# Selective state-space mixer and two-expert routed feed-forward layer with adaptive modulation

A Trainium2 kernel in raw Bass, and a series of changes to it. Each change is traced through the code, then its result is given.

The first half runs four batches through normalisation, convolution, a state scan and an output product, and the sync queue stores each batch's residual rows to `out`. Tokens are then placed in expert order into 17 subtiles of 128 rows, and `assign_units` groups the subtiles into five units and gives each unit an expert (the last unit may take both) and a start row. The second half loops over eight hidden blocks of 256. In each block the scalar engine and Pool (for block 0 the vector engine in place of Pool) split the weights into `Whi` and `Wlo` by block parity, the tensor engine runs `fc` and `proj` per unit, and the scalar and vector engines form the activation, and the vector engine sums `yP` into `acc`. At the end gated rows are added to `out` by indirect DMA; counted semaphores order all engines.

## The inputs

The reference program's inputs, by name, type and shape:

~~~text
L0_attn_x: float32 [4, 512, 512]
L0_attn_Wxproj: float32 [257, 512]
L0_attn_Winproj: float32 [128, 512]
L0_attn_Woutproj: float32 [512, 128]
L0_attn_conv_w: float32 [512, 1, 4]
L0_attn_conv_b: float32 [512]
L0_attn_A_log: float32 [128]
L0_attn_D: float32 [512]
L0_ffn_w_router: float32 [2, 512]
L0_ffn_w_fc: float32 [2, 2048, 512]
L0_ffn_w_proj: float32 [2, 512, 2048]
L0_c: float32 [4, 512]
L0_wmod: float32 [512, 3072]
~~~

## The kernel

This version passes the check below. Parts that the changes do not touch are left out, as marked.

~~~python
import concourse.bass as bass
from concourse import mybir
import numpy as np
from contextlib import ExitStack
F32 = mybir.dt.float32
F32R = mybir.dt.float32r
I32 = mybir.dt.int32
U32 = mybir.dt.uint32
ALU = mybir.AluOpType
ACT = mybir.ActivationFunctionType
P = 128
NB = 4
L = 512
DM = 512
S = 128
TAPS = 4
PAD = TAPS - 1
HID = 2048
NE = 2
TOK = NB * L
KT = DM // P
TJ = L // P
UNITS = (3, 4, 4, 4, 2)
NU = len(UNITS)
FIRST = (0, 3, 7, 11, 15)
NSUB = sum(UNITS)
WIDE = max(UNITS)
ROWS = NSUB * P
HB = 256
NHB = HID // HB
HM = HB // P
CH = 8
META = 4
XRING = 3
EPS = 1e-5
NO_TOKEN = 2 * TOK - 1
class Steps:
    def __init__(self, eng, sem):
        self.eng, self.sem, self.n = eng, sem, 0
    def mark(self, ins):
        ins.then_inc(self.sem, 1)
        self.n += 1
        return self.n
    def settle(self):
        self.eng.wait_ge(self.sem, self.n)
    def link(self, ins):
        self.mark(ins)
        self.settle()
def wait(eng, sem, count):
    if isinstance(count, int) and count <= 0:
        return
    eng.wait_ge(sem, count)
def build(nc, x, cT, wmod, wx, win, wout, conv_w, conv_b, A_log, Dvec, w_router, wffn, out):
    with ExitStack() as ctx:
        base = (nc.sbuf_base + 63) // 64 * 64
        def at(name, shape, dt, offset):
            return nc.alloc_sbuf_tensor_at(name, shape, dt, offset=base + offset)
        def sem(name):
            return ctx.enter_context(nc.semaphore(name))
        def psum(name):
            return ctx.enter_context(nc.psum_tensor(name, [P, 512], F32))
        CHB = CH * 512 * 4
# ... lines 63 to 65 left out
        XSB = KT * ROWS * 4
        o_acc = o_xs + 2 * XSB
        AB = HM * WIDE * P * 4
# ... lines 69 to 72 left out
        Wlo = at("Wlo", [P, 2, CH, 512], F32R, o_wlo)
        XSfull = at("XSfull", [P, KT, ROWS], F32, o_xs)
        XSlo = at("XSlo", [P, KT, ROWS], F32R, o_xs)
        XShi = at("XShi", [P, KT, ROWS], F32R, o_xs + XSB)
        acc = at("acc", [P, NSUB, DM], F32, o_acc)
        ahi = at("ahi", [P, HM, WIDE * P], F32R, o_a)
        a_full = at("a_full", [P, HM, WIDE * P], F32, o_a + AB)
        alo = at("alo", [P, HM, WIDE * P], F32R, o_a + AB)
        twice_h = at("twice_h", [P, HM, WIDE * P], F32, o_a + 2 * AB)
        EARLY = CHB // (DM * 4)
        gb_row = [at(f"gb_row{n}", [P, DM], F32, (o_raw if n < 2 * EARLY else o_wlo - 2 * CHB) + n * DM * 4) for n in range(NSUB)]
        ZB = TJ * DM * 4
        res = at("res", [P, 2, TJ, DM], F32, o_whi + CHB)
        z = [at(f"z{b}", [P, TJ, DM], F32, o) for b, o in enumerate((o_wlo + CHB, o_wlo + CHB + ZB, o_raw, o_raw + ZB))]
        bc = at("bc", [P, NB, DM], F32, o_wlo + CHB)
        z2 = at("z2", [P, TJ, DM], F32, o_wlo + CHB + ZB)
        cur = [o_xs + XSB]
        limit = [o_const]
        def take(name, shape, dt=F32):
            o = cur[0]
            cur[0] += (int(np.prod(shape[1:])) * 4 + 31) // 32 * 32
            assert cur[0] <= limit[0], (name, cur[0] - limit[0])
            return at(name, shape, dt, o)
# ... lines 96 to 183 left out
        reach = const("reach", [P, NU])
        behind = const("behind", [P, NU])
        taken = const("taken", [P, NU])
        ends = const("ends", [P, NU])
        startf = const("startf", [P, NU])
        startI = const("startI", [P, NU], I32)
        pickI = const("pickI", [P, NU + 1], I32)
        meta = const("meta", [P, 2, TJ, META])
        sorted_meta = const("sorted_meta", [P, NSUB, META])
        bank = [psum(f"bank{i}") for i in range(8)]
        pT = bank[0:2]
        pB, pC, pD, pX = bank[2:6]
        pO = bank[6:8]
        hP = (bank[0:2], bank[2:4])
        yP = bank[4:8]
        ga_dram = nc.dram_tensor("ga_rows", [NB, DM], F32, kind="Internal").ap()
        gb_dram = nc.dram_tensor("gb_rows", [NB, DM], F32, kind="Internal").ap()
        wd_dram = nc.dram_tensor("router_rows", [NB, DM], F32, kind="Internal").ap()
        meta_dram = nc.dram_tensor("sorted_rows", [ROWS, META], F32, kind="Internal").ap()
        s_c = sem("c_landed")
        s_wm = [sem(f"wmod_landed{i}") for i in range(6)]
        s_small = sem("small_landed")
        s_wt = sem("mixer_weights_landed")
        s_wr = sem("router_landed")
        s_gbc = sem("ga_broadcast_landed")
        s_bc = sem("router_rows_landed")
        s_md = sem("mod_stored")
        s_x = [sem(f"x_landed{b}") for b in range(NB)]
        s_raw = [sem("raw_fc_landed"), sem("raw_proj_landed")]
        s_mt = sem("sorted_meta_landed")
        s_x2o = [sem(f"residuals_stored{b}") for b in range(NB)]
        s_sc2 = [sem(f"meta_scattered{i}") for i in range(2)]
        SC2_TOTAL = (16 * (NB // 2 * TJ + 1), 16 * NB // 2 * TJ)
        s_gr = [sem(f"gb_row_landed{n}") for n in range(NSUB)]
        s_out = sem("out_scattered")
        s_pass = sem("waits_passed")
        s_const = sem("pool_consts")
        s_dconst = sem("dve_consts")
        s_sil = sem("silu_exp_done")
        s_silu = sem("silu_ready")
        s_cols = sem("mod_columns_ready")
        s_mm = sem("mod_row_done")
        s_wdb = sem("delta_weights_ready")
        s_Dga = sem("D_ga_ready")
# ... lines 228 to 299 left out
        NBLK = NB * TJ
        FROM_BACK = ROWS - P
        out_bank = (pO[0], pO[1], pX, pB)
        ORDER = (1, 2, 3, 0)
# ... lines 304 to 308 left out
        def _(sp):
            def load_wmod(n, row):
                sp.dma_start(wm[n][:, :, :], wmod[row]).then_inc(s_wm[n], 16)
            def load_x(b):
                wait(sp, s_x2, TJ * (b - XRING + 1))
                sp.dma_start(x_in[:, b % XRING], x[b]).then_inc(s_x[b], 16)
            sp.dma_start(c_sb[:, :], cT).then_inc(s_c, 16)
            load_x(0)
# ... lines 317 to 329 left out
            def store_rows(dram, n):
                sp.wait_ge(s_row, n + 1)
                for k in range(KT):
                    sp.dma_start(dram[:, P * k:P * k + P], rowT[NB * k:NB * k + NB, n, :]).then_inc(s_md, 16)
# ... lines 334 to 336 left out
                sp.dma_start(ga_bc[:, b, :], ga_dram[b].partition_broadcast(P)).then_inc(s_gbc, 16)
            store_rows(wd_dram, 1)
            sp.wait_ge(s_md, 128)
            sp.wait_ge(s_zT, KT)
            for b in range(NB):
                sp.dma_start(bc[:, b, :], wd_dram[b].partition_broadcast(P)).then_inc(s_bc, 16)
            load_x(3)
            def store_residuals(b):
                sp.wait_ge(s_x2, TJ * (b + 1))
                sp.dma_start(out[L * b:L * b + L].rearrange("(j p) d -> p j d", p=P), res[:, b % 2]).then_inc(s_x2o[b], 16)
            def load_raw(hb, i):
                sp.dma_start(raw[:, 4 * i:4 * i + 4], wffn[hb, :, 4 * i:4 * i + 4]).then_inc(s_raw[i], 16)
            store_residuals(0)
            sp.wait_ge(s_zT, KT * 3)
            load_raw(0, 0)
            store_rows(gb_dram, 2)
            store_residuals(1)
            sp.wait_ge(s_zT, KT * 4)
            load_raw(0, 1)
# ... lines 356 to 365 left out
            for i in range(2):
                sp.wait_ge(s_sc2[i], SC2_TOTAL[i])
            for u in range(NU):
                sp.dma_start(sorted_meta[:, FIRST[u]:FIRST[u] + UNITS[u], :],
                             meta_dram[bass.ds(start_row[u], P * UNITS[u]), :].rearrange("(s p) c -> p s c", p=P)).then_inc(s_mt, 16)
            with sp.Fori(2, NHB) as hb:
                for i in range(2):
                    sp.wait_ge(s_whi, CH * (hb - 1) + 4 * i + 4)
                    sp.wait_ge(s_wlo, CH * (hb - 1) + 4 * i + 4)
                    sp.dma_start(raw[:, 4 * i:4 * i + 4], wffn[hb, :, 4 * i:4 * i + 4]).then_inc(s_raw[i], 16)
        @block.gpsimd
        def _(pool):
# ... lines 378 to 381 left out
            pool.memset(gap[:, :], 0.0).then_inc(s_const, 1)
            pool.iota(colidx[:, :].bitcast(I32), pattern=[[1, P]], base=0, channel_multiplier=0).then_inc(s_const, 1)
            pool.wait_ge(s_const, 6)
            pool.affine_select(out=ident[:, :], in_=ident[:, :], compare_op=ALU.not_equal, fill=1.0, base=0,
                               pattern=[[-1, P]], channel_multiplier=1).then_inc(s_const, 1)
            pool.affine_select(out=before[:, :], in_=before[:, :], compare_op=ALU.is_gt, fill=0.0, base=0,
                               pattern=[[1, P]], channel_multiplier=-1).then_inc(s_const, 1)
            pool.iota(gap[:, 1:2].bitcast(I32), pattern=[[0, 1]], base=NO_TOKEN,
                      channel_multiplier=0).then_inc(s_const, 1)
            pool.memset(meta[:, :, :, :], 0.0).then_inc(s_pad, 1)
            for u in range(NU):
                left = NSUB - FIRST[u] - UNITS[u]
                pool.memset(width[:, u:u + 1], float(UNITS[u])).then_inc(s_vec, 1)
                pool.memset(reach[:, u:u + 1], float(UNITS[u] + left)).then_inc(s_vec, 1)
                pool.memset(behind[:, u:u + 1], float(P * left)).then_inc(s_vec, 1)
            pool.wait_ge(s_const, 9)
            pool.wait_ge(s_pad, 1)
            def low(hb, c):
                pool.wait_ge(s_whi, CH * hb + c + 1)
                pool.tensor_tensor(Wlo[:, hb % 2, c, :], raw[:, c, :], Whi[:, hb % 2, c, :].bitcast(F32),
                                   ALU.subtract).then_inc(s_wlo, 1)
            for b in range(NB):
                wait(pool, s_sc2[b % 2], 16 * TJ * (b // 2))
                pool.tensor_copy(meta[:, b % 2, :, 1:3].bitcast(I32), tokbat[:, TJ * b:TJ * b + TJ, :]).then_inc(s_tid, 1)
                pool.wait_ge(s_pos, b + 1)
                pool.wait_ge(s_tw, b + 1)
                pool.wait_ge(s_tid, b + 1)
                for j in range(TJ):
                    pool.indirect_dma_start(out=meta_dram, out_offset=bass.IndirectOffsetOnAxis(ap=posI[:, b % 2, j:j + 1], axis=0),
                                            in_=meta[:, b % 2, j, :], in_offset=None).then_inc(s_sc2[b % 2], 16)
            pool.wait_ge(s_n0, 1)
            pool.indirect_dma_start(out=meta_dram, out_offset=bass.IndirectOffsetOnAxis(ap=gapI[:, 0:1], axis=0),
                                    in_=gap[:, :], in_offset=None).then_inc(s_sc2[0], 16)
            with pool.Fori(1, NHB) as hb:
                with pool.Fori(0, CH) as c:
                    low(hb, c)
            def gather_gb(n):
                pool.indirect_dma_start(out=gb_row[n][:, :], out_offset=None, in_=gb_dram,
                                        in_offset=bass.IndirectOffsetOnAxis(
                                            ap=sorted_meta[:, n, 2:3].bitcast(I32), axis=0)).then_inc(s_gr[n], 16)
            pool.wait_ge(s_md, 192)
            pool.wait_ge(s_mt, 16 * NU)
            pool.wait_ge(s_whi, CH * NHB)
            pool.wait_ge(s_wlo, CH * NHB)
            for n in range(EARLY):
                gather_gb(n)
            pool.wait_ge(s_yy, NSUB * (NHB - 1))
            for n in range(EARLY, NSUB):
                gather_gb(n)
            for b in range(NB):
                pool.wait_ge(s_x2o[b], 16)
            for n in range(NSUB):
                pool.wait_ge(s_or, n + 1)
                pool.indirect_dma_start(out=out, out_offset=bass.IndirectOffsetOnAxis(ap=sorted_meta[:, n, 1:2].bitcast(I32), axis=0),
                                        in_=acc[:, n, :], in_offset=None, bounds_check=TOK - 1, oob_is_err=False,
                                        compute_op=ALU.add).then_inc(s_out, 16)
            pool.wait_ge(s_out, 16 * NSUB)
        @block.scalar
        def _(act):
            def guess1(b):
                act.wait_ge(s_zz, b + 1)
                act.activation(lnv[:, :], ve[:, :], ACT.Ln).then_inc(s_l0, 1)
                act.wait_ge(s_l0, b + 1)
                act.activation(r0[:, :], lnv[:, :], ACT.Exp, scale=-0.5).then_inc(s_r0, 1)
            def normalize1(b):
# ... lines 447 to 459 left out
            def last_tap(b):
                wait(act, s_y, TJ * (b - 1))
                for k in range(KT):
                    act.wait_ge(s_hT, KT * b + k + 1)
                    act.activation(xc[:, b % 2, k, :], hT[b % 2][:, k, PAD:PAD + L], ACT.Identity,
                                   bias=cb[:, k:k + 1], scale=cw[:, k, PAD:TAPS]).then_inc(s_y0, 1)
# ... lines 466 to 472 left out
            def log_part(b):
                act.wait_ge(s_w1, 2 * b + 2)
                act.activation(lw[:, :], w1[:, :], ACT.Ln).then_inc(s_lw, 1)
            def decay(b):
                act.wait_ge(s_dl, b + 1)
                act.activation(dA[:, :], delta[:, :], ACT.Exp, scale=Acol[:, 0:1]).then_inc(s_dA, 1)
            def guess2(b):
                act.wait_ge(s_ve2, b + 1)
                act.activation(lnv2[:, :], ve2[:, :], ACT.Ln).then_inc(s_l2, 1)
                act.wait_ge(s_l2, b + 1)
                act.activation(r02[:, :], lnv2[:, :], ACT.Exp, scale=-0.5).then_inc(s_r2, 1)
# ... lines 484 to 491 left out
            def margin_exp(b):
                act.wait_ge(s_al, b + 1)
                act.activation(eal[:, :], al[:, :], ACT.Exp, scale=-1.0).then_inc(s_ea, 1)
            def diagonals(b):
                wait(act, s_y, TJ * (b - 1))
                for k in range(KT):
                    act.activation(diag[:, b % 2, k, :], ident[:, :], ACT.Identity, scale=Dga[:, k, b:b + 1]).then_inc(s_diag, 1)
            def split(hb, c):
                act.activation(Whi[:, hb % 2, c, :], raw[:, c, :], ACT.Copy).then_inc(s_whi, 1)
            def place(b):
# ... lines 502 to 507 left out
                for j in range(TJ):
# ... lines 509 to 516 left out
                    if b < NB - 1:
                        act.wait_ge(s_e0, KT * (n + 1))
                        act.activation(XSfull[:, :, bass.ds(first[j] + (FROM_BACK - P * n), P)],
                                       XSfull[:, :, bass.ds(first[j], P)], ACT.Copy).then_inc(s_e1, 1)
            act.preload_act_table_set("natural_log_exp_and_others")
            act.wait_ge(s_c, 16)
# ... lines 523 to 542 left out
            for b in range(NB):
# ... lines 544 to 547 left out
                if b == NB - 1:
                    for c in range(CH):
                        act.wait_ge(s_raw[c // 4], 16)
                        split(0, c)
                if b > 0:
# ... lines 553 to 572 left out
            def high_rows(u):
                for k in range(KT):
                    act.activation(XShi[:, k, bass.ds(start_row[u], P * UNITS[u])], XSfull[:, k, bass.ds(start_row[u], P * UNITS[u])],
                                   ACT.Copy).then_inc(s_xhi, 1)
            def job(par, hb, u, between=()):
                i, w = NU * hb + u, P * UNITS[u]
                for m in range(HM):
                    act.wait_ge(s_h[m], i + 1)
                    wait(act, s_af[m], i)
                    act.activation(twice_h[:, m, 0:w], hP[(par + u) % 2][m][:, 0:w], ACT.Relu).then_inc(s_relu[m], 1)
                for n in between:
                    high_rows(n)
                for m in range(HM):
                    act.wait_ge(s_q2[m], i + 1)
                    if m < HM - 1:
                        wait(act, s_au, i)
                    else:
                        wait(act, s_yy, NSUB * hb + FIRST[u])
                    act.activation(ahi[:, m, 0:w], twice_h[:, m, 0:w], ACT.Square, scale=0.5).then_inc(s_ah[m], 1)
                    act.activation(a_full[:, m, 0:w], twice_h[:, m, 0:w], ACT.Square, scale=0.5).then_inc(s_af[m], 1)
            def split_two(par, hb, u):
                act.wait_ge(s_raw[(u - 1) // 2], 16 * (hb + 1))
                for c in (2 * u - 2, 2 * u - 1):
                    act.activation(Whi[:, 1 - par, c, :], raw[:, c, :], ACT.Copy).then_inc(s_whi, 1)
            high_rows(0)
            high_rows(1)
            for u in range(NU):
                job(0, 0, u, (u + 2,) if u + 2 < NU else ())
                if u == 1:
                    for b in range(NB):
                        act.wait_ge(s_x2o[b], 16)
                if u > 0:
                    split_two(0, 1, u)
            def block_of_units(par, hb):
                job(par, hb, 0)
                act.wait_ge(s_yy, NSUB * hb)
                for u in range(1, NU):
                    job(par, hb, u)
                    split_two(par, hb + 1, u)
            with act.Fori(0, NHB // 2 - 1) as pair:
                block_of_units(1, 2 * pair + 1)
                block_of_units(0, 2 * pair + 2)
            for u in range(NU):
                job(1, NHB - 1, u)
        @block.tensor
        def _(pe):
            def mod_columns(r):
                pe.wait_ge(s_wm[r], 16)
                if r in (2, 3):
                    pe.wait_ge(s_cols, r if r == 3 else 1)
                for m in range(KT):
                    for k in range(KT):
# ... lines 625 to 628 left out
            def turn_columns(n, src):
                o = P * (n + 1)
                pe.transpose(turn_bank[n][0:KT * NB, o:o + P], src.rearrange("p k b -> p (k b)"), ident[:, :]).then_inc(s_tr, 1)
# ... lines 632 to 649 left out
            def delta_product(b):
                wait(pe, s_dl, b)
                for k in range(KT):
                    pe.wait_ge(s_hT, KT * b + k + 1)
                    mm = pe.matmul(pD[:, :], wdb[:, k, :], hT[b % 2][:, k, PAD:PAD + L], start=(k == 0), stop=(k == KT - 1))
                mm.then_inc(s_pd, 1)
            def C_product(b):
                wait(pe, s_hm, b)
                for k in range(KT):
                    mm = pe.matmul(pC[:, :], wx_sb[:, k, S:2 * S], hT[b % 2][:, k, PAD:PAD + L],
                                   start=(k == 0), stop=(k == KT - 1))
                mm.then_inc(s_pb, 1)
            def B_product(b):
                wait(pe, s_x2, TJ * b)
                for k in range(KT):
                    mm = pe.matmul(pB[:, :], wx_sb[:, k, 0:S], hT[b % 2][:, k, PAD:PAD + L],
                                   start=(k == 0), stop=(k == KT - 1))
                mm.then_inc(s_pb, 1)
            def state_product(b):
                for k in range(KT):
                    pe.wait_ge(s_cv, KT * b + k + 1)
                    mm = pe.matmul(pX[:, :], win_sb[:, k, :], xc[:, b % 2, k, :], start=(k == 0), stop=(k == KT - 1))
                mm.then_inc(s_px, 1)
            def skip_product(b, j):
# ... lines 674 to 677 left out
                if j == 1:
                    wait(pe, s_x2, TJ * b)
                    if b == 0:
                        pe.wait_ge(s_row, 2)
# ... lines 682 to 689 left out
            def state_output(b, j):
                pe.matmul(out_bank[j][:, :], hs[:, P * j:P * j + P], woutg[b][:, :], start=False, stop=True).then_inc(s_y, 1)
            def prefix(b):
                pe.wait_ge(s_m1, b + 1)
                pe.wait_ge(s_x2, TJ * (b + 1))
                pe.matmul(pO[0][:, 0:TJ], before[:, :], m1[:, :], start=True, stop=True).then_inc(s_pf, 1)
                pe.matmul(pO[0][:, TJ:2 * TJ], ones[:, :], m1[:, :], start=True, stop=True).then_inc(s_pf, 1)
# ... lines 697 to 767 left out
            PARTS = ((0, 0), (0, 1), (1, 0))
            W, XS, A = (Whi, Wlo), (XShi, XSlo), (ahi, alo)
            def fc(par, hb, u, landing=False):
                i, w = NU * hb + u, P * UNITS[u]
                def body(pieces):
                    for m in range(HM):
                        for c0, c1, e in pieces:
                            n = 0
                            for k in range(KT):
                                if landing and m == 0:
                                    pe.wait_ge(s_xhi, k + 1)
                                    pe.wait_ge(s_xlo, k + 1)
                                for wp, xp in PARTS:
                                    o = HB * (k % 2) + P * m
                                    mm = pe.matmul(hP[(par + u) % 2][m][:, c0:c1], W[wp][:, par, 2 * e + k // 2, o:o + P],
                                                   XS[xp][:, k, bass.ds(start_row[u] + c0, c1 - c0)],
                                                   start=(n == 0), stop=(n == 3 * KT - 1))
                                    n += 1
                        mm.then_inc(s_h[m], 1)
                for m in range(HM):
                    wait(pe, s_q2[m], i - 1)
                with pe.If(pick[u] > 0):
                    body(((0, w, 1),))
                with pe.Else():
                    if u < NU - 1:
                        body(((0, w, 0),))
                    else:
                        with pe.If(pick[NU] > 0):
                            body(((0, P, 0), (P, 2 * P, 1)))
                        with pe.Else():
                            body(((0, w, 0),))
            def proj(par, hb, u):
                i = NU * hb + u
                def body(experts):
                    for m in range(HM):
                        for s in range(UNITS[u]):
                            for n, (ap, wp) in enumerate(PARTS):
                                mm = pe.matmul(yP[s][:, :], A[ap][:, m, P * s:P * s + P], W[wp][:, par, 4 + 2 * experts[s] + m, :],
                                               start=(m == 0 and n == 0), stop=(m == HM - 1 and n == 2))
                            if m == HM - 1:
                                mm.then_inc(s_yy, 1)
                        if m < HM - 1:
                            mm.then_inc(s_au, 1)
                wait(pe, s_yu, NSUB * hb + FIRST[u])
                for m in range(HM):
                    pe.wait_ge(s_al2[m], i + 1)
                with pe.If(pick[u] > 0):
                    body([1] * UNITS[u])
                with pe.Else():
                    if u < NU - 1:
                        body([0] * UNITS[u])
                    else:
                        with pe.If(pick[NU] > 0):
                            body([0, 1])
                        with pe.Else():
                            body([0, 0])
            def fc_weights_ready(hb):
                pe.wait_ge(s_whi, CH * hb + CH // 2)
                pe.wait_ge(s_wlo, CH * hb + CH // 2)
            def proj_weights_ready(hb):
                pe.wait_ge(s_whi, CH * (hb + 1))
                pe.wait_ge(s_wlo, CH * (hb + 1))
            def rest_of_block(par, hb, last=False):
                fc(par, hb, 1)
                proj_weights_ready(hb)
                proj(par, hb, 0)
                for u in range(2, NU):
                    fc(par, hb, u)
                    proj(par, hb, u - 1)
                if not last:
                    fc_weights_ready(hb + 1)
                    fc(1 - par, hb + 1, 0)
                proj(par, hb, NU - 1)
# ... lines 841 to 847 left out
                    pe.wait_ge(s_xlo, KT * (u + 1))
                fc(0, 0, u, landing=(u == 0))
                if u == 0:
                    proj_weights_ready(0)
                if u > 0:
                    proj(0, 0, u - 1)
            fc_weights_ready(1)
            fc(1, 1, 0)
            proj(0, 0, NU - 1)
            with pe.Fori(0, NHB // 2 - 1) as pair:
                rest_of_block(1, 2 * pair + 1)
                rest_of_block(0, 2 * pair + 2)
            rest_of_block(1, NHB - 1, last=True)
        @block.vector
        def _(dve):
            own = Steps(dve, s_dve)
            def stats(rows, stt, mvt, vet, done):
                if rows is not None:
                    for j in range(TJ):
                        own.mark(dve.bn_stats(stt[:, j, :], rows(j)))
                own.settle()
# ... lines 869 to 871 left out
                own.settle()
                dve.tensor_scalar(vet[:, :], mvt[:, :, 1], EPS, None, ALU.add).then_inc(done, 1)
            def newton(vet, guess, tmp, rst, mvt, nmt, ready):
                own.link(dve.tensor_tensor(tmp[:, :], guess[:, :], guess[:, :], ALU.mult))
                own.link(dve.tensor_tensor(tmp[:, :], tmp[:, :], vet[:, :], ALU.mult))
                own.link(dve.tensor_scalar(tmp[:, :], tmp[:, :], -0.5, 1.5, ALU.mult, ALU.add))
                own.link(dve.tensor_tensor(rst[:, :], guess[:, :], tmp[:, :], ALU.mult))
                dve.scalar_tensor_tensor(nmt[:, :], mvt[:, :, 0], -1.0, rst[:, :], ALU.mult, ALU.mult).then_inc(ready, 1)
            def stats1(b):
                dve.wait_ge(s_x[b], 16)
                wait(dve, s_rs, b)
                stats(lambda j: x_in[:, b % XRING, j, :], st, mv, ve, s_zz)
            def newton1(b):
                dve.wait_ge(s_r0, b + 1)
                dve.wait_ge(s_zz, b + 1)
                wait(dve, s_z, TJ * b)
                newton(ve, r0, tt, rs, mv, nm, s_rs)
# ... lines 889 to 900 left out
            def softplus_residue(b):
                dve.wait_ge(s_u, b + 1)
                dve.tensor_scalar(w1[:, :], eabs[:, :], 1.0, None, ALU.add).then_inc(s_w1, 1)
                dve.wait_ge(s_w1, 2 * b + 1)
                own.link(dve.scalar_tensor_tensor(eabs[:, :], w1[:, :], -1.0, eabs[:, :], ALU.add, ALU.subtract))
                dve.sem_inc(s_w1, 1)
            def softplus(b):
                dve.wait_ge(s_lw, b + 1)
                own.link(dve.tensor_tensor(lw[:, :], lw[:, :], eabs[:, :], ALU.subtract))
                dve.scalar_tensor_tensor(delta[:, :], pD[:, :], 0.0, lw[:, :], ALU.max, ALU.add).then_inc(s_dl, 1)
# ... lines 911 to 916 left out
                dve.wait_ge(s_bu, b + 1)
                dve.wait_ge(s_dA, b + 1)
                wait(dve, s_y, TJ * b)
                own.link(dve.tensor_tensor_scan(hs[:, :], dA[:, :], Bu[:, :], 0.0, ALU.mult, ALU.add))
                dve.tensor_tensor(hs[:, :], hs[:, :], pC[:, :], ALU.mult).then_inc(s_hm, 1)
            def residual(b, n):
                j = ORDER[n]
                dve.wait_ge(s_y, TJ * b + n + 1)
                if n == 0:
                    if b >= 2:
                        dve.wait_ge(s_x2o[b - 2], 16)
                dve.tensor_tensor(res[:, b % 2, j, :], out_bank[j][:, :], x_in[:, b % XRING, j, :], ALU.add).then_inc(s_x2, 1)
            def row_stats2(b, n):
                j = ORDER[n]
                dve.wait_ge(s_x2, TJ * b + n + 1)
                if n == 0:
                    wait(dve, s_rs2, b)
                own.mark(dve.bn_stats(st2[:, j, :], res[:, b % 2, j, :]))
            def stats2(b):
                stats(None, st2, mv2, ve2, s_ve2)
            def newton2(b):
                dve.wait_ge(s_r2, b + 1)
                dve.wait_ge(s_ve2, b + 1)
                wait(dve, s_z2, TJ * b)
                newton(ve2, r02, tt2, rs2, mv2, nm2, s_rs2)
            def margin_products(b):
                if b == 0:
                    dve.wait_ge(s_bc, 16 * NB)
                for j in range(TJ):
                    dve.wait_ge(s_x2, TJ * (b + 1))
                    wait(dve, s_q, TJ * b + j)
                    dve.tensor_tensor_reduce(junk[:, :], res[:, b % 2, j, :], bc[:, b, :], 1.0, 0.0, ALU.mult, ALU.add,
                                             q[:, j:j + 1]).then_inc(s_q, 1)
            def margins(b):
# ... lines 951 to 956 left out
                wait(dve, s_pf, 2 * b)
                dve.tensor_scalar(m1[:, :], lg[:, :], 0.0, None, ALU.is_gt).then_inc(s_m1, 1)
                dve.scalar_tensor_tensor(al[:, :], lg[:, :], -1.0, lg[:, :], ALU.mult, ALU.max).then_inc(s_al, 1)
            def candidates(b):
                dve.wait_ge(s_m1, b + 1)
                own.link(dve.tensor_tensor(pos[:, :], m1[:, :], back[:, TJ * b:TJ * b + TJ], ALU.mult))
                own.mark(dve.tensor_tensor(pos[:, :], pos[:, :], tokF[:, TJ * b:TJ * b + TJ], ALU.add))
                own.mark(dve.tensor_scalar(cand[:, :], m1[:, :], pback[:, 0:1], tokF[:, 0:1], ALU.mult, ALU.add))
            def ranks(b):
# ... lines 966 to 971 left out
                wait(dve, s_e0, KT * TJ * (b - 1))
                dve.tensor_tensor(offI[:, b % 2, :], blkF[:, TJ * b:TJ * b + TJ], excl[:, :], ALU.subtract).then_inc(s_off, 1)
                own.link(dve.tensor_tensor(rank[:, :], excl[:, :], pO[0][:, 0:TJ], ALU.add))
                dve.sem_inc(s_rk, 1)
            def permutations(b):
                wait(dve, s_pz, TJ * b)
                for j in range(TJ):
                    dve.tensor_scalar(perm[:, j, :], colidx[:, :], place_col[:, j:j + 1], None, ALU.is_equal).then_inc(s_pm, 1)
            def positions(b):
                wait(dve, s_sc2[b % 2], 16 * TJ * (b // 2))
                dve.tensor_tensor(posI[:, b % 2, :], pos[:, :], rank[:, :], ALU.subtract).then_inc(s_pos, 1)
            def top_weight(b):
                dve.wait_ge(s_ea, b + 1)
                own.link(dve.tensor_scalar(den[:, :], eal[:, :], 1.0, None, ALU.add))
                dve.wait_ge(s_pad, 1)
                dve.reciprocal(meta[:, b % 2, :, 0:1], den[:, :].rearrange("p (j o) -> p j o", o=1)).then_inc(s_tw, 1)
            def mod_columns(r, n, one):
                o = KT * NB * (r + 1)
                dve.wait_ge(s_mm, r + 1)
                return dve.tensor_scalar(cols[:, n, :, :].rearrange("p k b -> p (k b)"), mod_bank[r][:, o:o + KT * NB], one, None, ALU.add)
            def assign_units():
                dve.wait_ge(s_vec, 3 * NU)
                own.link(dve.tensor_scalar(n0f[:, :], run[:, :], -1.0, float(TOK), ALU.mult, ALU.add))
                own.link(dve.tensor_scalar(begun[:, :], blkF[:, :], n0f[:, 0:1], None, ALU.is_lt))
                level = begun[:, :].rearrange("p (a f) -> p a f", f=4)
                own.mark(dve.tensor_reduce(total[:, 0:1], begun[:, :], mybir.AxisListType.X, ALU.add))
                own.link(dve.tensor_tensor(over[:, :], level[:, 1:4, 0], level[:, 1:4, 1], ALU.subtract))
                own.link(dve.tensor_tensor(front[:, 1:4], level[:, 0:3, 3], over[:, :], ALU.subtract))
                own.link(dve.tensor_reduce(total[:, 1:2], front[:, 1:4], mybir.AxisListType.X, ALU.add))
                own.link(dve.scalar_tensor_tensor(rest[:, 0:1], total[:, 1:2], -4.0, total[:, 0:1], ALU.mult, ALU.add))
                own.link(dve.tensor_scalar(front[:, 0:1], rest[:, 0:1], 3.0, None, ALU.is_ge))
                own.link(dve.scalar_tensor_tensor(rest[:, 1:2], front[:, 0:1], -3.0, rest[:, 0:1], ALU.mult, ALU.add))
                own.mark(dve.tensor_scalar(front[:, 4:5], rest[:, 1:2], 1.0, None, ALU.is_ge))
                own.link(dve.tensor_scalar(front[:, 5:6], rest[:, 1:2], 2.0, None, ALU.is_ge))
                dve.tensor_scalar(pickI[:, :], front[:, :], -2.0, 2.0, ALU.mult, ALU.add).then_inc(s_unit, 1)
                own.mark(dve.tensor_tensor(startf[:, :], front[:, 0:NU], reach[:, :], ALU.mult))
                own.link(dve.tensor_tensor(taken[:, :], front[:, 0:NU], width[:, :], ALU.mult))
                own.link(dve.tensor_tensor_scan(ends[:, :], ones[:, 0:NU], taken[:, :], 0.0, ALU.mult, ALU.add))
                own.link(dve.tensor_tensor(startf[:, :], ends[:, :], startf[:, :], ALU.subtract))
                own.link(dve.scalar_tensor_tensor(startf[:, :], startf[:, :], float(P), behind[:, :], ALU.mult, ALU.add))
                dve.tensor_copy(startI[:, :], startf[:, :]).then_inc(s_unit, 1)
                dve.wait_ge(s_unit, 2)
            def clamp(n, signal):
                g = cols[:, n, :, :].rearrange("p k b -> p (k b)")
                own.mark(dve.tensor_scalar(sign[:, :], g, 0.0, 2.0, ALU.is_ge, ALU.mult))
                own.link(dve.scalar_tensor_tensor(size[:, :], g, -1.0, g, ALU.mult, ALU.max))
                own.link(dve.tensor_scalar(size[:, :], size[:, :], 0.25, None, ALU.max))
                dve.scalar_tensor_tensor(g, sign[:, :], -1.0, size[:, :], ALU.add, ALU.mult).then_inc(signal, 1)
            def turned_rows(n):
                o = P * (n + 1)
                dve.wait_ge(s_tr, n + 1)
                dve.tensor_copy(rowT[:, n, :], turn_bank[n][0:KT * NB, o:o + P]).then_inc(s_row, 1)
            def router_columns(n, src):
                for k in range(KT):
                    dve.tensor_scalar(wdcol[:, n, k, :], cols[:, src, k, :], wdiff[:, k:k + 1], None, ALU.mult).then_inc(s_wd, 1)
            def out_weights(b):
                dve.wait_ge(s_gbc, 16 * NB)
                dve.tensor_tensor(woutg[b][:, :], wout_sb[:, :], ga_bc[:, b, :], ALU.mult).then_inc(s_wg, 1)
            def lows(cs):
                for c in cs:
                    dve.wait_ge(s_whi, c + 1)
                    dve.tensor_tensor(Wlo[:, 0, c, :], raw[:, c, :], Whi[:, 0, c, :].bitcast(F32), ALU.subtract).then_inc(s_wlo, 1)
            own.mark(dve.memset(ones[:, :], 1.0))
            own.mark(dve.memset(run[:, :], 0.0))
# ... lines 1036 to 1051 left out
            dve.wait_ge(s_A, 1)
            dve.tensor_scalar(Acol[:, :], Acol[:, :], -1.0, None, ALU.mult).then_inc(s_An, 1)
            dve.wait_ge(s_wt, 48)
            for k in range(KT):
# ... lines 1056 to 1067 left out
            for k in range(KT):
                dve.tensor_scalar(Dga[:, k, :], cols[:, 2, k, :], Dv[:, k:k + 1], None, ALU.mult).then_inc(s_Dga, 1)
            taps = {}
            conv(0, 0, range(KT), taps)
# ... lines 1072 to 1141 left out
            for j in range(TJ):
# ... lines 1143 to 1145 left out
                for k in range(KT):
                    dve.tensor_scalar(XSfull[:, k, bass.ds(first[j] + (FROM_BACK - P * n), P)], place_bank[b][j][:, P * k:P * k + P],
                                      cols[:, 3, k, b:b + 1], cols[:, 4, k, b:b + 1], ALU.mult, ALU.add).then_inc(s_e1d, 1)
            dve.tensor_scalar(gapI[:, :], tokF[:, 0:1], n0f[:, 0:1], None, ALU.add).then_inc(s_n0, 1)
            positions(b)
            top_weight(b)
            start_row = [dve.value_load(startI[0:1, u:u + 1], min_val=0, max_val=ROWS - P * UNITS[u]) for u in range(NU)]
            def low_rows(u):
                for k in range(KT):
                    dve.wait_ge(s_xhi, KT * u + k + 1)
                    dve.tensor_tensor(XSlo[:, k, bass.ds(start_row[u], P * UNITS[u])], XSfull[:, k, bass.ds(start_row[u], P * UNITS[u])],
                                      XShi[:, k, bass.ds(start_row[u], P * UNITS[u])].bitcast(F32), ALU.subtract).then_inc(s_xlo, 1)
            def twice(par, hb, u):
                i, w = NU * hb + u, P * UNITS[u]
                for m in range(HM):
                    dve.wait_ge(s_relu[m], i + 1)
                    dve.tensor_tensor(twice_h[:, m, 0:w], twice_h[:, m, 0:w], hP[(par + u) % 2][m][:, 0:w], ALU.add).then_inc(s_q2[m], 1)
            def low(hb, u):
                i, w = NU * hb + u, P * UNITS[u]
                for m in range(HM):
                    dve.wait_ge(s_af[m], i + 1)
                    dve.tensor_tensor(alo[:, m, 0:w], a_full[:, m, 0:w], ahi[:, m, 0:w].bitcast(F32),
                                      ALU.subtract).then_inc(s_al2[m], 1)
            def accumulate(mode, hb, u):
                for s in range(UNITS[u]):
                    n = FIRST[u] + s
                    dve.wait_ge(s_yy, NSUB * hb + n + 1)
                    if mode == "first":
                        dve.tensor_copy(acc[:, n, :], yP[s][:, :]).then_inc(s_yu, 1)
                    else:
                        dve.tensor_tensor(acc[:, n, :], acc[:, n, :], yP[s][:, :], ALU.add).then_inc(s_yu, 1)
            def finish_rows(u):
                if u == 0:
                    dve.wait_ge(s_mt, 16 * NU)
                for n in range(FIRST[u], FIRST[u] + UNITS[u]):
                    dve.wait_ge(s_yu, NSUB * (NHB - 1) + n + 1)
                    dve.wait_ge(s_gr[n], 16)
                    dve.scalar_tensor_tensor(acc[:, n, :], acc[:, n, :], sorted_meta[:, n, 0:1], gb_row[n][:, :], ALU.mult,
                                             ALU.mult).then_inc(s_or, 1)
            low_rows(0)
            low_rows(1)
            lows(range(4, CH))
            for u in range(NU):
                twice(0, 0, u)
                if u + 2 < NU:
                    low_rows(u + 2)
                if u > 0:
                    accumulate("first", 0, u - 1)
                low(0, u)
            def block_of_units(par, hb, mode="add"):
                twice(par, hb, 0)
                accumulate(mode, hb - 1, NU - 1)
                low(hb, 0)
                for u in range(1, NU):
                    twice(par, hb, u)
                    accumulate("add", hb, u - 1)
                    low(hb, u)
            block_of_units(1, 1, "first")
            block_of_units(0, 2)
            with dve.Fori(1, NHB // 2 - 1) as pair:
                block_of_units(1, 2 * pair + 1)
                block_of_units(0, 2 * pair + 2)
            twice(1, NHB - 1, 0)
            accumulate("add", NHB - 2, NU - 1)
            low(NHB - 1, 0)
            for u in range(1, NU):
                twice(1, NHB - 1, u)
                accumulate("add", NHB - 1, u - 1)
                low(NHB - 1, u)
                finish_rows(u - 1)
            accumulate("add", NHB - 1, NU - 1)
            finish_rows(NU - 1)
def kernel(**inputs):
    import concourse.bacc as bacc
    from concourse.bass_utils import run_bass_kernel_spmd as run_spmd
    a = {k.removeprefix("L0_"): np.asarray(v) for k, v in inputs.items()}
    def rows(m):
        return m.reshape(m.shape[0] // P, P, -1).transpose(1, 0, 2)
    fc = a["ffn_w_fc"].reshape(NE, NHB, HB, KT, P).transpose(1, 4, 0, 3, 2).reshape(NHB, P, CH // 2, 512)
    proj = a["ffn_w_proj"].reshape(NE, DM, NHB, HM, P).transpose(2, 4, 0, 3, 1).reshape(NHB, P, CH // 2, 512)
    arrays = {
# ... lines 1227 to 1241 left out
    args = [nc.dram_tensor(k, v.shape, mybir.dt.from_np(v.dtype), kind="ExternalInput").ap() for k, v in arrays.items()]
    out = nc.dram_tensor("out", (TOK, DM), F32, kind="ExternalOutput").ap()
# ... lines 1244 to 1247 left out
~~~

## The check

Each version is built for the chip and then run in the instruction-level simulator with its race detector on. The run must end, and the outputs must be finite and agree with the reference within bounds. A version can fail by a data race (a PSUM bank conflict among them), a semaphore race, a deadlock, NaN or inf, wrong values, a read of memory that it has not written, or a refusal by the build. The simulator fills memory that was never written with NaN and refuses most reads of bytes that still belong to an earlier tile.

## Change 1, to the kernel above

~~~diff
--- before.py
+++ after.py
@@ -996,11 +996,11 @@
                 level = begun[:, :].rearrange("p (a f) -> p a f", f=4)
                 own.mark(dve.tensor_reduce(total[:, 0:1], begun[:, :], mybir.AxisListType.X, ALU.add))
                 own.link(dve.tensor_tensor(over[:, :], level[:, 1:4, 0], level[:, 1:4, 1], ALU.subtract))
-                own.link(dve.tensor_tensor(front[:, 1:4], level[:, 0:3, 3], over[:, :], ALU.subtract))
-                own.link(dve.tensor_reduce(total[:, 1:2], front[:, 1:4], mybir.AxisListType.X, ALU.add))
+                own.link(dve.tensor_tensor(front[:, 0:3], level[:, 0:3, 3], over[:, :], ALU.subtract))
+                own.link(dve.tensor_reduce(total[:, 1:2], front[:, 0:3], mybir.AxisListType.X, ALU.add))
                 own.link(dve.scalar_tensor_tensor(rest[:, 0:1], total[:, 1:2], -4.0, total[:, 0:1], ALU.mult, ALU.add))
-                own.link(dve.tensor_scalar(front[:, 0:1], rest[:, 0:1], 3.0, None, ALU.is_ge))
-                own.link(dve.scalar_tensor_tensor(rest[:, 1:2], front[:, 0:1], -3.0, rest[:, 0:1], ALU.mult, ALU.add))
+                own.link(dve.tensor_scalar(front[:, 3:4], rest[:, 0:1], 3.0, None, ALU.is_ge))
+                own.link(dve.scalar_tensor_tensor(rest[:, 1:2], front[:, 3:4], -3.0, rest[:, 0:1], ALU.mult, ALU.add))
                 own.mark(dve.tensor_scalar(front[:, 4:5], rest[:, 1:2], 1.0, None, ALU.is_ge))
                 own.link(dve.tensor_scalar(front[:, 5:6], rest[:, 1:2], 2.0, None, ALU.is_ge))
                 dve.tensor_scalar(pickI[:, :], front[:, :], -2.0, 2.0, ALU.mult, ALU.add).then_inc(s_unit, 1)
~~~

The change moves the flags of three units in `front` from columns 1 to 3 to columns 0 to 2, and the flag tested against 3.0 from column 0 to column 3. Two things are to be checked: whether every column of `front` is written before `pickI` reads it, and whether each column `u` of `front` describes a unit of `UNITS[u]` subtiles.

`pickI` has `NU + 1` = 6 columns and is computed from all of `front`. The new lines write `front[:, 0:3]`, `front[:, 3:4]`, `front[:, 4:5]` and `front[:, 5:6]`. Only column 4 uses `own.mark`, and the `own.link` on column 5 right after it settles both. All six columns are complete when `pickI` reads them.

Columns 0 to 2 now hold the flags counted with -4.0 and column 3 the flag counted with -3.0. `UNITS` is still `(3, 4, 4, 4, 2)`, and `width` and `reach` are filled from it: unit 0 has three subtiles, unit 3 has four.

With eight flags set in `begun`, columns 0 and 1 are 1, `rest` is 8 - 4·2 = 0, and columns 3 to 5 are 0. `taken` then sums to 3 + 4 = 7. Unit 4 starts at row 7·128 = 896 with `pick[4]` = 2, so `fc` and `proj` apply expert 1's weights to expert 0's eighth subtile. Counts 4, 6, 10, 12 and 14 also fall one short; 3 and 5 run one over. Finite but wrong rows reach `out`.

Verdict: it gives wrong values.

Result: the version gave wrong values.

~~~text
output 0 (4, 512, 512): relative error 2.983e-01 (under 2e-2 is asked for); farthest at (3, 325, 399): -587.9984741210938 for 417.23858642578125
~~~

## Change 2, to the kernel above

~~~diff
--- before.py
+++ after.py
@@ -423,18 +423,28 @@
             pool.wait_ge(s_mt, 16 * NU)
             pool.wait_ge(s_whi, CH * NHB)
             pool.wait_ge(s_wlo, CH * NHB)
-            for n in range(EARLY):
-                gather_gb(n)
-            pool.wait_ge(s_yy, NSUB * (NHB - 1))
-            for n in range(EARLY, NSUB):
-                gather_gb(n)
             for b in range(NB):
                 pool.wait_ge(s_x2o[b], 16)
-            for n in range(NSUB):
-                pool.wait_ge(s_or, n + 1)
-                pool.indirect_dma_start(out=out, out_offset=bass.IndirectOffsetOnAxis(ap=sorted_meta[:, n, 1:2].bitcast(I32), axis=0),
-                                        in_=acc[:, n, :], in_offset=None, bounds_check=TOK - 1, oob_is_err=False,
-                                        compute_op=ALU.add).then_inc(s_out, 16)
+            def gather_on(unit, rows):
+                pool.wait_ge(s_h[0], unit + 1)
+                for n in rows:
+                    gather_gb(n)
+            def add_rows(u):
+                for n in range(FIRST[u], FIRST[u] + UNITS[u]):
+                    pool.wait_ge(s_or, n + 1)
+                    pool.indirect_dma_start(out=out, out_offset=bass.IndirectOffsetOnAxis(ap=sorted_meta[:, n, 1:2].bitcast(I32), axis=0),
+                                            in_=acc[:, n, :], in_offset=None, bounds_check=TOK - 1, oob_is_err=False,
+                                            compute_op=ALU.add).then_inc(s_out, 16)
+            last = NU * (NHB - 1)
+            gather_on(last - 2, range(0, 4))
+            gather_on(last - 1, range(4, EARLY))
+            pool.wait_ge(s_yy, NSUB * (NHB - 1))
+            gather_on(last, range(EARLY, EARLY + 3))
+            gather_on(last + 1, range(EARLY + 3, EARLY + 6))
+            add_rows(0)
+            gather_on(last + 2, range(EARLY + 6, NSUB))
+            for u in range(1, NU):
+                add_rows(u)
             pool.wait_ge(s_out, 16 * NSUB)
         @block.scalar
         def _(act):
~~~

The change starts the `gb_row` gathers in groups paced by `s_h[0]`, and issues the output additions of unit 0 before the last group of gathers. Two things are to be checked: whether each `gb_row` slot has lost its last weight reader when its gather is issued, and whether the `s_or` counts awaited in `add_rows(0)` can be reached without the gathers queued behind it.

`EARLY` is 16384 / 2048 = 8, so rows 0 to 7 lie in `raw`. Pool reaches their gathers past `s_whi` and `s_wlo` at `CH * NHB` = 64, when every chunk of `raw` has been split and subtracted. Rows 8 to 16 lie behind `raw`, the last exactly at `o_wlo`, parity 0. All of them follow `pool.wait_ge(s_yy, NSUB * (NHB - 1))`, count 119, the end of block 6, which is the last block of parity 0. The Trainium skill, "TensorE: Matmul & The Clock Gate", states that matmuls complete in program order, so block 6's `fc` reads are over too. The `s_h[0]` waits only delay gathers further.

`add_rows(0)` awaits `s_or` at 1, 2 and 3. `finish_rows(0)` signals these after `s_gr[0]` to `s_gr[2]`, whose rows left in the first group. Ahead of it the vector engine waits for `s_relu`, `s_yy` and `s_af`, which come from the scalar and tensor engines. The last group needs `s_h[0]` at 38, and that `fc` needs `s_q2` at 36, from `twice(1, NHB - 1, 0)`. Row 14 is first wanted in `finish_rows(3)`, so no circle forms.

Verdict: it passes the check.

Result: the version passed the check.

## Change 3, to the kernel above

~~~diff
--- before.py
+++ after.py
@@ -20,9 +20,9 @@
 TOK = NB * L
 KT = DM // P
 TJ = L // P
-UNITS = (3, 4, 4, 4, 2)
+UNITS = (4, 4, 4, 3, 2)
 NU = len(UNITS)
-FIRST = (0, 3, 7, 11, 15)
+FIRST = (0, 4, 8, 12, 15)
 NSUB = sum(UNITS)
 WIDE = max(UNITS)
 ROWS = NSUB * P
@@ -590,9 +590,9 @@
                         wait(act, s_yy, NSUB * hb + FIRST[u])
                     act.activation(ahi[:, m, 0:w], twice_h[:, m, 0:w], ACT.Square, scale=0.5).then_inc(s_ah[m], 1)
                     act.activation(a_full[:, m, 0:w], twice_h[:, m, 0:w], ACT.Square, scale=0.5).then_inc(s_af[m], 1)
-            def split_two(par, hb, u):
-                act.wait_ge(s_raw[(u - 1) // 2], 16 * (hb + 1))
-                for c in (2 * u - 2, 2 * u - 1):
+            def split_half(par, hb, i):
+                act.wait_ge(s_raw[i], 16 * (hb + 1))
+                for c in range(4 * i, 4 * i + 4):
                     act.activation(Whi[:, 1 - par, c, :], raw[:, c, :], ACT.Copy).then_inc(s_whi, 1)
             high_rows(0)
             high_rows(1)
@@ -601,17 +601,17 @@
                 if u == 1:
                     for b in range(NB):
                         act.wait_ge(s_x2o[b], 16)
-                if u > 0:
-                    split_two(0, 1, u)
+                if u in (1, 2):
+                    split_half(0, 1, u - 1)
             def block_of_units(par, hb):
                 job(par, hb, 0)
                 act.wait_ge(s_yy, NSUB * hb)
                 for u in range(1, NU):
                     job(par, hb, u)
-                    split_two(par, hb + 1, u)
-            with act.Fori(0, NHB // 2 - 1) as pair:
-                block_of_units(1, 2 * pair + 1)
-                block_of_units(0, 2 * pair + 2)
+                    if u in (1, 2):
+                        split_half(par, hb + 1, u - 1)
+            for hb in range(1, NHB - 1):
+                block_of_units(hb % 2, hb)
             for u in range(NU):
                 job(1, NHB - 1, u)
         @block.tensor
@@ -854,9 +854,8 @@
             fc_weights_ready(1)
             fc(1, 1, 0)
             proj(0, 0, NU - 1)
-            with pe.Fori(0, NHB // 2 - 1) as pair:
-                rest_of_block(1, 2 * pair + 1)
-                rest_of_block(0, 2 * pair + 2)
+            for hb in range(1, NHB - 1):
+                rest_of_block(hb % 2, hb)
             rest_of_block(1, NHB - 1, last=True)
         @block.vector
         def _(dve):
@@ -996,11 +995,11 @@
                 level = begun[:, :].rearrange("p (a f) -> p a f", f=4)
                 own.mark(dve.tensor_reduce(total[:, 0:1], begun[:, :], mybir.AxisListType.X, ALU.add))
                 own.link(dve.tensor_tensor(over[:, :], level[:, 1:4, 0], level[:, 1:4, 1], ALU.subtract))
-                own.link(dve.tensor_tensor(front[:, 1:4], level[:, 0:3, 3], over[:, :], ALU.subtract))
-                own.link(dve.tensor_reduce(total[:, 1:2], front[:, 1:4], mybir.AxisListType.X, ALU.add))
+                own.link(dve.tensor_tensor(front[:, 0:3], level[:, 0:3, 3], over[:, :], ALU.subtract))
+                own.link(dve.tensor_reduce(total[:, 1:2], front[:, 0:3], mybir.AxisListType.X, ALU.add))
                 own.link(dve.scalar_tensor_tensor(rest[:, 0:1], total[:, 1:2], -4.0, total[:, 0:1], ALU.mult, ALU.add))
-                own.link(dve.tensor_scalar(front[:, 0:1], rest[:, 0:1], 3.0, None, ALU.is_ge))
-                own.link(dve.scalar_tensor_tensor(rest[:, 1:2], front[:, 0:1], -3.0, rest[:, 0:1], ALU.mult, ALU.add))
+                own.link(dve.tensor_scalar(front[:, 3:4], rest[:, 0:1], 3.0, None, ALU.is_ge))
+                own.link(dve.scalar_tensor_tensor(rest[:, 1:2], front[:, 3:4], -3.0, rest[:, 0:1], ALU.mult, ALU.add))
                 own.mark(dve.tensor_scalar(front[:, 4:5], rest[:, 1:2], 1.0, None, ALU.is_ge))
                 own.link(dve.tensor_scalar(front[:, 5:6], rest[:, 1:2], 2.0, None, ALU.is_ge))
                 dve.tensor_scalar(pickI[:, :], front[:, :], -2.0, 2.0, ALU.mult, ALU.add).then_inc(s_unit, 1)
@@ -1201,10 +1200,8 @@
                     accumulate("add", hb, u - 1)
                     low(hb, u)
             block_of_units(1, 1, "first")
-            block_of_units(0, 2)
-            with dve.Fori(1, NHB // 2 - 1) as pair:
-                block_of_units(1, 2 * pair + 1)
-                block_of_units(0, 2 * pair + 2)
+            for hb in range(2, NHB - 1):
+                block_of_units(hb % 2, hb)
             twice(1, NHB - 1, 0)
             accumulate("add", NHB - 2, NU - 1)
             low(NHB - 1, 0)
~~~

The change reorders `UNITS` to put the three-subtile unit fourth, moves the `front` columns, splits weights by halves in `split_half`, and unrolls three block loops. Two things are to be checked: whether `front`, `FIRST` and `UNITS` agree on every unit's width and start, and whether `split_half` writes each half of `Whi` only after its old readers finish and `raw` has landed.

`FIRST` is the running sum of `UNITS`: 0, 4, 8, 12, 15, with 17 in all. Columns 0 to 2 of `front` carry the flags counted with -4.0, column 3 the flag counted with -3.0, and columns 4 and 5 the unit of two. With eight flags in `begun`, columns 0 and 1 are set and `taken` sums to 8. Units 0 and 1 start at subtiles 0 and 4, units 4, 3 and 2 at 8, 10 and 13. They tile all 17 subtiles.

`split_half(par, hb + 1, u - 1)` writes parity `1 - par`, last used by block `hb - 1`. `act.wait_ge(s_yy, NSUB * hb)` precedes both halves, and the Trainium skill, "TensorE: Matmul & The Clock Gate", has matmuls complete in program order, so that block's weight reads are over. Its `proj_weights_ready` had also waited for every `s_wlo`, which ends the reads of `Whi` by Pool, or by the vector engine's `lows` for block 0. `s_raw[i]` is awaited at 16 times the new block number plus one, so half `i` has landed. For block 1 the four `s_x2o` waits come first.

Unrolled, `hb % 2` keeps each block's parity.

Verdict: it passes the check.

Result: the version passed the check.

## Change 4, on top of change 3

~~~diff
--- before.py
+++ after.py
@@ -423,18 +423,28 @@
             pool.wait_ge(s_mt, 16 * NU)
             pool.wait_ge(s_whi, CH * NHB)
             pool.wait_ge(s_wlo, CH * NHB)
-            for n in range(EARLY):
-                gather_gb(n)
-            pool.wait_ge(s_yy, NSUB * (NHB - 1))
-            for n in range(EARLY, NSUB):
-                gather_gb(n)
             for b in range(NB):
                 pool.wait_ge(s_x2o[b], 16)
-            for n in range(NSUB):
-                pool.wait_ge(s_or, n + 1)
-                pool.indirect_dma_start(out=out, out_offset=bass.IndirectOffsetOnAxis(ap=sorted_meta[:, n, 1:2].bitcast(I32), axis=0),
-                                        in_=acc[:, n, :], in_offset=None, bounds_check=TOK - 1, oob_is_err=False,
-                                        compute_op=ALU.add).then_inc(s_out, 16)
+            def gather_on(unit, rows):
+                pool.wait_ge(s_h[0], unit + 1)
+                for n in rows:
+                    gather_gb(n)
+            def add_rows(u):
+                for n in range(FIRST[u], FIRST[u] + UNITS[u]):
+                    pool.wait_ge(s_or, n + 1)
+                    pool.indirect_dma_start(out=out, out_offset=bass.IndirectOffsetOnAxis(ap=sorted_meta[:, n, 1:2].bitcast(I32), axis=0),
+                                            in_=acc[:, n, :], in_offset=None, bounds_check=TOK - 1, oob_is_err=False,
+                                            compute_op=ALU.add).then_inc(s_out, 16)
+            last = NU * (NHB - 1)
+            gather_on(last - 2, range(0, 4))
+            gather_on(last - 1, range(4, EARLY))
+            pool.wait_ge(s_yy, NSUB * (NHB - 1))
+            gather_on(last, range(EARLY, EARLY + 3))
+            gather_on(last + 1, range(EARLY + 3, EARLY + 6))
+            add_rows(0)
+            gather_on(last + 2, range(EARLY + 6, NSUB))
+            for u in range(1, NU):
+                add_rows(u)
             pool.wait_ge(s_out, 16 * NSUB)
         @block.scalar
         def _(act):
@@ -1200,8 +1210,10 @@
                     accumulate("add", hb, u - 1)
                     low(hb, u)
             block_of_units(1, 1, "first")
-            for hb in range(2, NHB - 1):
-                block_of_units(hb % 2, hb)
+            block_of_units(0, 2)
+            with dve.Fori(1, NHB // 2 - 1) as pair:
+                block_of_units(1, 2 * pair + 1)
+                block_of_units(0, 2 * pair + 2)
             twice(1, NHB - 1, 0)
             accumulate("add", NHB - 2, NU - 1)
             low(NHB - 1, 0)
~~~

The change paces the `gb_row` gathers by `s_h[0]`, issues `add_rows(0)` before the last gathers, and returns the vector engine's middle blocks to a `Fori` loop. Two things are to be checked: whether `add_rows(0)` waits only for `s_or` counts that need no later gather, and whether the loop runs the same blocks with the same parities and semaphore counts as the unrolled code.

`UNITS[0]` is 4, so `add_rows(0)` awaits `s_or` at 1 to 4. `finish_rows(0)` signals these after `s_yu` at 120 to 123 and `s_gr[0]` to `s_gr[3]`, and rows 0 to 3 are the whole first group. Ahead of it the vector engine runs `twice`, `accumulate` and `low`, which wait for `s_relu`, `s_yy` and `s_af`; none of these comes from Pool. The group left behind, rows 14 to 16, is first needed by `finish_rows(3)`, rows 12 to 14. The `fc` that brings `s_h[0]` to 38 waits for `s_q2` at 36, from `twice(1, NHB - 1, 0)`, and stands behind `proj(1, NHB - 1, 0)`, whose `s_yu` and `s_al2` counts come from vector instructions ahead of `finish_rows(0)`. Rows 8 and up also stay behind `s_yy` at 119, the end of block 6.

`NHB // 2 - 1` is 3, so `dve.Fori(1, NHB // 2 - 1)` makes two trips: blocks 3, 4, 5 and 6 with parities 1, 0, 1, 0. Block 2, parity 0, stands before it. Every count is an expression in `hb`: at `pair` = 1, unit 0 awaits `s_relu[m]` at 5·3 + 1 = 16, and its first projected row awaits `s_yy` at 52. These equal the unrolled numbers.

Verdict: it passes the check.

Result: the version passed the check.

## Change 5, on top of change 3

~~~diff
--- before.py
+++ after.py
@@ -79,8 +79,11 @@
         a_full = at("a_full", [P, HM, WIDE * P], F32, o_a + AB)
         alo = at("alo", [P, HM, WIDE * P], F32R, o_a + AB)
         twice_h = at("twice_h", [P, HM, WIDE * P], F32, o_a + 2 * AB)
-        EARLY = CHB // (DM * 4)
-        gb_row = [at(f"gb_row{n}", [P, DM], F32, (o_raw if n < 2 * EARLY else o_wlo - 2 * CHB) + n * DM * 4) for n in range(NSUB)]
+        OWN = FIRST[NU - 2]
+        def old_weights(name, i):
+            return at(name, [P, DM], F32, (o_raw if i < 2 * CHB // (DM * 4) else o_wlo - 2 * CHB) + i * DM * 4)
+        GATES = (0, 1, 2, 3, NSUB - 2, NSUB - 1, 4, 5, 6, 7, 8, 9, 10, 11, 12, 13, 14)
+        gb_row = [old_weights(f"gb_row{n}", GATES.index(n)) for n in range(NSUB)]
         ZB = TJ * DM * 4
         res = at("res", [P, 2, TJ, DM], F32, o_whi + CHB)
         z = [at(f"z{b}", [P, TJ, DM], F32, o) for b, o in enumerate((o_wlo + CHB, o_wlo + CHB + ZB, o_raw, o_raw + ZB))]
@@ -190,6 +193,8 @@
         pickI = const("pickI", [P, NU + 1], I32)
         meta = const("meta", [P, 2, TJ, META])
         sorted_meta = const("sorted_meta", [P, NSUB, META])
+        own_row = [old_weights(f"own_row{n}", NSUB + n) for n in range(UNITS[NU - 2])] + \
+                  [const(f"own_row{n}", [P, DM]) for n in range(UNITS[NU - 2], NSUB - OWN)]
         bank = [psum(f"bank{i}") for i in range(8)]
         pT = bank[0:2]
         pB, pC, pD, pX = bank[2:6]
@@ -215,6 +220,9 @@
         s_sc2 = [sem(f"meta_scattered{i}") for i in range(2)]
         SC2_TOTAL = (16 * (NB // 2 * TJ + 1), 16 * NB // 2 * TJ)
         s_gr = [sem(f"gb_row_landed{n}") for n in range(NSUB)]
+        s_own = [sem(f"own_row_landed{n}") for n in range(NSUB - OWN)]
+        s_pre = [sem(f"own_row_{what}") for what in ("scaled", "added")]
+        s_clear = sem("own_rows_cleared")
         s_out = sem("out_scattered")
         s_pass = sem("waits_passed")
         s_const = sem("pool_consts")
@@ -389,6 +397,8 @@
             pool.iota(gap[:, 1:2].bitcast(I32), pattern=[[0, 1]], base=NO_TOKEN,
                       channel_multiplier=0).then_inc(s_const, 1)
             pool.memset(meta[:, :, :, :], 0.0).then_inc(s_pad, 1)
+            for n in range(UNITS[NU - 2], NSUB - OWN):
+                pool.memset(own_row[n][:, :], 0.0).then_inc(s_clear, 1)
             for u in range(NU):
                 left = NSUB - FIRST[u] - UNITS[u]
                 pool.memset(width[:, u:u + 1], float(UNITS[u])).then_inc(s_vec, 1)
@@ -423,18 +433,50 @@
             pool.wait_ge(s_mt, 16 * NU)
             pool.wait_ge(s_whi, CH * NHB)
             pool.wait_ge(s_wlo, CH * NHB)
-            for n in range(EARLY):
+            for b in range(NB):
+                pool.wait_ge(s_x2o[b], 16)
+            def gather_own(n):
+                pool.indirect_dma_start(out=own_row[n - OWN][:, :], out_offset=None, in_=out,
+                                        in_offset=bass.IndirectOffsetOnAxis(ap=sorted_meta[:, n, 1:2].bitcast(I32), axis=0),
+                                        bounds_check=TOK - 1, oob_is_err=False).then_inc(s_own[n - OWN], 16)
+            def unit_begun(unit):
+                pool.wait_ge(s_h[0], unit + 1)
+            def add_rows(u):
+                for n in range(FIRST[u], FIRST[u] + UNITS[u]):
+                    pool.wait_ge(s_or, n + 1)
+                    pool.indirect_dma_start(out=out, out_offset=bass.IndirectOffsetOnAxis(ap=sorted_meta[:, n, 1:2].bitcast(I32), axis=0),
+                                            in_=acc[:, n, :], in_offset=None, bounds_check=TOK - 1, oob_is_err=False,
+                                            compute_op=ALU.add).then_inc(s_out, 16)
+            def put_rows(u):
+                for n in range(FIRST[u], FIRST[u] + UNITS[u]):
+                    pool.wait_ge(s_or, n + 1)
+                    pool.indirect_dma_start(out=out, out_offset=bass.IndirectOffsetOnAxis(ap=sorted_meta[:, n, 1:2].bitcast(I32), axis=0),
+                                            in_=acc[:, n, :], in_offset=None, bounds_check=TOK - 1,
+                                            oob_is_err=False).then_inc(s_out, 16)
+            last = NU * (NHB - 1)
+            unit_begun(last - 2)
+            for n in range(4):
+                gather_gb(n)
+            pool.wait_ge(s_clear, NSUB - OWN - UNITS[NU - 2])
+            for n in range(NSUB - 2, NSUB):
+                gather_own(n)
+            unit_begun(last - 1)
+            for n in (NSUB - 2, NSUB - 1, 4, 5):
                 gather_gb(n)
             pool.wait_ge(s_yy, NSUB * (NHB - 1))
-            for n in range(EARLY, NSUB):
+            unit_begun(last)
+            for n in range(6, OWN):
                 gather_gb(n)
-            for b in range(NB):
-                pool.wait_ge(s_x2o[b], 16)
-            for n in range(NSUB):
-                pool.wait_ge(s_or, n + 1)
-                pool.indirect_dma_start(out=out, out_offset=bass.IndirectOffsetOnAxis(ap=sorted_meta[:, n, 1:2].bitcast(I32), axis=0),
-                                        in_=acc[:, n, :], in_offset=None, bounds_check=TOK - 1, oob_is_err=False,
-                                        compute_op=ALU.add).then_inc(s_out, 16)
+            unit_begun(last + 1)
+            for n in range(OWN, NSUB - 2):
+                gather_gb(n)
+                gather_own(n)
+            for n in range(NSUB - OWN):
+                pool.wait_ge(s_own[n], 16)
+            for u in range(NU - 2):
+                add_rows(u)
+            for u in range(NU - 2, NU):
+                put_rows(u)
             pool.wait_ge(s_out, 16 * NSUB)
         @block.scalar
         def _(act):
@@ -1173,10 +1215,10 @@
                         dve.tensor_copy(acc[:, n, :], yP[s][:, :]).then_inc(s_yu, 1)
                     else:
                         dve.tensor_tensor(acc[:, n, :], acc[:, n, :], yP[s][:, :], ALU.add).then_inc(s_yu, 1)
-            def finish_rows(u):
+            def finish_rows(u, rows=slice(None)):
                 if u == 0:
                     dve.wait_ge(s_mt, 16 * NU)
-                for n in range(FIRST[u], FIRST[u] + UNITS[u]):
+                for n in range(FIRST[u], FIRST[u] + UNITS[u])[rows]:
                     dve.wait_ge(s_yu, NSUB * (NHB - 1) + n + 1)
                     dve.wait_ge(s_gr[n], 16)
                     dve.scalar_tensor_tensor(acc[:, n, :], acc[:, n, :], sorted_meta[:, n, 0:1], gb_row[n][:, :], ALU.mult,
~~~

The change gathers rows of `out` into `own_row` for the last two units, stores those units with `put_rows` without accumulation, and rearranges the `gb_row` slots and gathers. Two things are to be checked: whether every reused weight slot is free when a gather into `gb_row` or `own_row` writes it, and whether `acc` includes the residual from `own_row` before `put_rows` stores it.

`GATES` puts rows 0 to 3 in slots 0 to 3 and rows 15, 16, 4 and 5 in slots 4 to 7, all inside `raw`. They are gathered behind `s_whi` and `s_wlo` at 64, when `raw` has no readers left. Rows 6 to 14 take slots 8 to 16, and `own_row` for rows 12 to 14 takes slots 17 to 19, chunks 1 to 3 of `Wlo` parity 0. Those gathers follow `s_yy` at 119, the end of block 6, the last block of parity 0. The other two own rows are constants, cleared before `s_clear` reaches 2. The slots are free.

Pool awaits every `s_own`, so the residual rows do land. On the vector engine `finish_rows` multiplies `acc[:, n, :]` by `sorted_meta[:, n, 0:1]` and `gb_row[n]`, and raises `s_or` on that same instruction. `own_row` is not among its operands. `put_rows` awaits `s_or` at `n + 1` and stores `acc` without `compute_op=ALU.add`, so it replaces what `store_residuals` had put in `out`. The tokens of rows 12 to 16, five subtiles, keep only their gated expert term and lose the residual.

Verdict: it gives wrong values.

Result: the version gave wrong values.

~~~text
output 0 (4, 512, 512): relative error 1.474e-01 (under 2e-2 is asked for); farthest at (2, 323, 152): -12.486188888549805 for 789.4468994140625
~~~
